# A change to a kernel

A Trainium2 kernel in raw Bass. Each change is traced through the code before it is run; then its result is given, and at the end why.

## The inputs

From the reference program:

~~~python
kernel_name = 'mk_hybrid_d2_jaxref_r4_50afb2'
~~~

The reference program's inputs, by name, type and shape:

~~~text
L0_attn_a_x: float32 [8, 1024, 256]
L0_attn_a_Wq: float32 [256, 256]
L0_attn_a_bq: float32 [256]
L0_attn_a_Wk: float32 [256, 256]
L0_attn_a_bk: float32 [256]
L0_attn_a_Wv: float32 [256, 256]
L0_attn_a_bv: float32 [256]
L0_attn_b_q_w: float32 [1024, 256]
L0_attn_b_k_w: float32 [256, 256]
L0_attn_b_v_w: float32 [256, 256]
L0_attn_b_o_w: float32 [256, 1024]
L0_attn_b_dw_r: float32 [256, 1, 7]
L0_attn_b_pw_r: float32 [256, 256]
L0_attn_b_dw_i: float32 [256, 1, 7]
L0_attn_b_pw_i: float32 [256, 256]
L0_attn_b_gate_w: float32 [256, 256]
L0_attn_b_alpha_raw: float32 [1]
L0_ffn_Wg: float32 [8, 256]
L0_ffn_W1: float32 [8, 256, 1024]
L0_ffn_b1: float32 [8, 1024]
L0_ffn_W2: float32 [8, 1024, 256]
L0_ffn_b2: float32 [8, 256]
L1_attn_a_Wq: float32 [256, 512]
L1_attn_a_Wk: float32 [256, 512]
L1_attn_a_Wv: float32 [256, 512]
L1_attn_a_Wo: float32 [512, 256]
L1_attn_b_Wqkv: float32 [768, 256]
L1_attn_b_bqkv: float32 [768]
L1_attn_b_Wout: float32 [256, 256]
L1_attn_b_bout: float32 [256]
L1_ffn_weight: float32 [256, 256]
L1_ffn_aux_weight1: float32 [256, 256]
L1_ffn_aux_weight2: float32 [256, 256]
L1_ffn_bias: float32 [256]
~~~

## The kernel

This version passes the check below. Parts that the changes do not touch are left out, as marked.

~~~python
from contextlib import ExitStack
import numpy as np
import concourse.bass as bass
from concourse import mybir
P = 128
F32 = mybir.dt.float32
BF16 = mybir.dt.bfloat16
F16 = mybir.dt.float16
F32R = mybir.dt.float32r
U32 = mybir.dt.uint32
I32 = mybir.dt.int32
ALU = mybir.AluOpType
ACT = mybir.ActivationFunctionType
AX_X = mybir.AxisListType.X
BATCH, SEQ, HID = 8, 1024, 256
HC = HID // P
TB = SEQ // P
NT = BATCH * TB
EPS = 1e-5
def past(index, least):
    return not isinstance(index, int) or index >= least
def skewed(eng, count, phases, unroll=2):
# ... lines 23 to 40 left out
    for at in range(first + blocks * unroll, count + latest):
        step(at, at % unroll)
class Chain:
    def __init__(self, eng, sem):
        self.eng, self.sem, self.n = eng, sem, 0
    def then(self, ins):
# ... lines 47 to 72 stand in the diff
        return self.ctx.enter_context(self.nc.sbuf_tensor(f"{self.tag}_{name}", shape, dt))
# ... lines 74 to 109 stand in the diff
            return ctx.enter_context(nc.sbuf_tensor(f"{tag}_{name}", shape, dt))
        def ps(name, shape, dt=F32):
            return ctx.enter_context(nc.psum_tensor(f"{tag}_{name}", shape, dt))
# ... lines 113 to 115 left out
        pre = sb("pre", [P, 4, HID])
# ... lines 117 to 120 left out
        step, var_ready, std_ready = sem("step"), sem("var_ready"), sem("std_ready")
        stored = sem("stored")
        psT_ready, xT_ready, psY_ready = sem("psT_ready"), sem("xT_ready"), sem("psY_ready")
        pre_ready, th_ready, x_ready = sem("pre_ready"), sem("th_ready"), sem("x_ready")
        with nc.Block() as block:
            @block.sync
            def _(sp):
                sp.dma_start(wc[:], R.centred_dram).then_inc(wc_loaded, 16)
                sp.dma_start(bias_all[:], bias.rearrange("(a d) -> a d", a=1).broadcast_to([P, HID])).then_inc(bias_loaded, 16)
                if out is not None:
                    for b in range(BATCH):
                        sp.wait_ge(x_ready, TB * (b + 1))
                        sp.dma_start(out[b].rearrange("(j p) d -> p j d", p=P), R.X[:, b * TB:(b + 1) * TB, :]).then_inc(stored, 16)
                    sp.wait_ge(stored, 16 * BATCH)
# ... lines 135 to 157 left out
            def _(act):
                def copy_xT(i):
                    act.wait_ge(psT_ready, i + 1)
                    if i >= RING:
                        act.wait_ge(psY_ready, i - RING + 1)
                    nc.scalar.copy(xT[:, i % RING].rearrange("p c t -> p (c t)"), psT[i % len(psT)][:, 0:HID]).then_inc(xT_ready, 1)
                def tanh(i):
                    act.wait_ge(pre_ready, i + 1)
                    if i >= 4:
                        act.wait_ge(x_ready, i - 3)
                    nc.scalar.activation(th[:, i % 4], pre[:, i % 4], ACT.Tanh).then_inc(th_ready, 1)
                std_of_var(nc, act, R, var_ready, std_ready)
                for i in range(AHEAD):
                    copy_xT(i)
                for i in range(NT):
                    if i + AHEAD < NT:
                        copy_xT(i + AHEAD)
# ... lines 175 to 181 stand in the diff
                    if i >= 4:
                        dve.wait_ge(th_ready, i - 3)
                    nc.vector.scalar_tensor_tensor(out=pre[:, i % 4], in0=psY[i % len(psY)][:, 0:HID], scalar=R.rstd[:, i:i + 1],
                                                   in1=bias_all[:], op0=ALU.mult, op1=ALU.add).then_inc(pre_ready, 1)
                def stats(i):
                    dve.wait_ge(x_ready, i + 1)
                    nc.vector.bn_stats(R.raw[:, i, :], R.X[:, i, :])
                for i in range(NT + 4):
                    if i < NT:
                        add_bias(i)
                    if out is None and i >= 4:
# ... lines 193 to 198 stand in the diff
def top_k_experts(nc, R, tag, A, C, before, with_weights=False):
    E, F, K = 8, 1024, 128
    NF = F // P
    ROUNDS = K // 8
    PAIRS = E * BATCH // 2
    PE_ = BATCH // 2
    with Stage(nc, tag) as st:
        sb, ps, sem = st.sb, st.ps, st.sem
        QUARTERS, QF = 4, NF // 2
# ... lines 208 to 227 left out
        gathered_from, summed = R.xn_dram, R.sum_dram
        w_high, w_ready, b2_ready = sem("w_high"), sem("w_ready"), sem("b2_ready")
        HALF = SEQ // 2
        ROWS = BATCH * E
        RING = 16
        with Stage(nc, tag + "r") as rt:
# ... lines 234 to 258 left out
            with nc.Block() as block:
# ... lines 260 to 396 left out
                    nc.scalar.copy(back[:, 1], ban[6][:, ROWS:P]).then_inc(r_["back_ready"], 1)
# ... lines 398 to 404 stand in the diff
                    dve.wait_ge(r_["sum_ready"], 1)
                    c.then(nc.vector.tensor_tensor(Lx[:], R.L[:], R.rstd[:, :, None].broadcast_to(by_tile), ALU.mult))
                    c.then(nc.vector.tensor_tensor(L[:], wg_sum[:, None, :].broadcast_to(by_tile), R.shift[:, :, None].broadcast_to(by_tile), ALU.mult))
                    c.then(nc.vector.tensor_tensor(L[:], L[:], Lx[:], ALU.add))
                    c.then(nc.vector.tensor_reduce(Lsum[:], L[:], AX_X, ALU.max))
                    nc.vector.tensor_tensor(Lx[:], L[:], Lsum[:, :, None].broadcast_to(by_tile), ALU.subtract).then_inc(r_["shifted"], 1)
# ... lines 411 to 413 left out
                    for h in range(2):
                        tiles = slice(h * TB // 2, (h + 1) * TB // 2)
                        ins = nc.vector.tensor_tensor(L[:].rearrange("p (j h b) e -> p h b j e", j=TB // 2, h=2)[:, h],
# ... lines 417 to 438 left out
                    c.then(nc.vector.tensor_tensor(first, ban[4][:, 0:ROWS], back[:, 0], ALU.is_ge))
# ... lines 440 to 442 left out
                    c.then(nc.vector.tensor_tensor(gap, ban[6][:, 0:ROWS], back[:, 1], ALU.subtract))
                    c.then(nc.vector.tensor_tensor(chosen, gap, first, ALU.mult))
# ... lines 445 to 450 stand in the diff
                            pool.wait_ge(stored[i // 4 % PARTS], 16 * (i // RING))
                        nc.gpsimd.tensor_scalar(xn[:, i % RING], R.X[:, i, :], R.rstd[:, i:i + 1], R.shift[:, i:i + 1],
                                                ALU.mult, ALU.add).then_inc(r_["pool_xn"], 1)
                    mine = [i for i in range(NT) if shared_out(i)]
                    for i in mine[:12]:
                        normalize(i)
                    for q in range(QUARTERS):
                        pool.wait_ge(w_high, q + 1)
                        if q == QUARTERS - 1:
                            nc.gpsimd.tensor_copy(b2[:, 0], b2_raw[:]).then_inc(b2_ready, PE_)
                        nc.gpsimd.tensor_tensor(w_parts[:, 0, 1, q], w_raw[:, q], w_parts[:, 0, 0, q].bitcast(F32), ALU.subtract
                                                ).then_inc(w_ready, 1)
                    for i in mine[12:]:
                        normalize(i)
        gate_g = gate[:].rearrange("p e b -> p (e b)")
# ... lines 466 to 480 stand in the diff
            rows_ready, x_turned, xT_ready, up_done, h_ready = (ex.sem("rows_ready"), ex.sem("x_turned"), ex.sem("xT_ready"),
                                                               ex.sem("up_done"), ex.sem("h_ready"))
            x_high, h_low = ex.sem("x_high"), ex.sem("h_low")
            PARTS = ((0, 0), (0, 1), (1, 0))
            down_done, pre_ready, y_ready, turns = (ex.sem("down_done"), ex.sem("pre_ready"), ex.sem("y_ready"),
                                                     [ex.sem("turns0"), ex.sem("turns1")])
            with nc.Block() as block:
                @block.sync
                def _(sp):
                    with sp.Fori(1, E) as e:
# ... lines 491 to 500 stand in the diff
                        pair = rows[:, s, :]
                        if past(t, 2):
                            pool.wait_ge(x_turned, t - 1)
                        if past(t, U):
                            for u in range(2):
                                b = 2 * (s % PE_) + u
                                pool.wait_ge(scattered[b], 4 * (t - s % PE_) - 16 + scattered_before)
# ... lines 508 to 517 left out
                    def scatter(t, s):
# ... lines 519 to 522 left out
                        for u in range(2):
                            b = 2 * (s % PE_) + u
# ... lines 525 to 533 stand in the diff
                        pe.wait_ge(fetched[s % 4], 8 * (t - s % 4) + 32 + fetched_before)
# ... lines 535 to 600 left out
                def _(dve):
# ... lines 602 to 623 left out
                    def split_h(t, s):
# ... lines 625 to 628 left out
                    def add_b2(t, s):
                        for u in range(2):
# ... lines 631 to 636 left out
                            nc.vector.tensor_tensor(pre[:, u], by[u][:, 0:HID], b2[:, s // PE_], ALU.add).then_inc(pre_ready, 1)
                    def weigh(t, s):
                        for u in range(2):
                            dve.wait_ge(pre_ready, 2 * t + u + 1)
                            if past(t, 2):
                                b = 2 * ((s - 2) % PE_) + u
                                dve.wait_ge(scattered[b], 4 * (t - 2 - (s - 2) % PE_) + 16 + scattered_before)
# ... lines 644 to 655 stand in the diff
    FROM = (LOW, CH // 2 + LOW)
    CB = SEQ // CH
    TAPS = 7
    HEADS, KV, HD, E = 16, 4, 64, 8
    PRS = HEADS // 2
    T = CB * LOW
    ON_PE = (HC - 1, 1)
    PAIRS = [(c, r) for c in range(HC) for r in range(2)]
# ... lines 664 to 669 left out
    with Stage(nc, "sp") as st:
        sb, ps, sem = st.sb, st.ps, st.sem
# ... lines 672 to 677 left out
        XK = sb("XK", [P, 2, HC, G, 2, STEPS, 2 * LOW])
# ... lines 679 to 688 left out
        late = sb("late", [P, 26 * HID])
        def part(n, count=4):
# ... lines 691 to 701 left out
        for name, to in (("gate_w", gwT), ("q_w", qwT), ("k_w", None), ("v_w", vwT), ("pw_r", pwT[0]), ("pw_i", pwT[1]), ("o_w", owT)):
            src = A[f"L0_attn_b_{name}"]
            rows, cols = src.shape
# ... lines 705 to 708 left out
        for n, (src, staged, to) in enumerate(jobs):
            rows, cols = src.shape
            places = [(c, r) for c in range(cols // P) for r in range(rows // P)]
            for k in range(0, len(places), 4):
                blocks.append((n, [staged[:, r, c * P:(c + 1) * P] for c, r in places[k:k + 4]], k * P))
        NBLOCK = len(blocks)
        def by_act(n):
            return n % 2 == 0
# ... lines 717 to 722 stand in the diff
        alpha_exp, alpha_ready, alpha_step = (sem(n) for n in "alpha_exp alpha_ready alpha_step".split())
        xn_ready, xp_ready, f_done, f_ready = (sem(n) for n in "xn_ready xp_ready f_done f_ready".split())
        z_done, g_ready, g_stored = (sem(n) for n in "z_done g_ready g_stored".split())
        gx_in = [sem(f"gx_in{s}") for s in range(STEPS)]
        XL_ready, q_done, k_done, v_done, q_ready, k_ready, v_ready = (
            sem(n) for n in "XL_ready q_done k_done v_done q_ready k_ready v_ready".split())
# ... lines 729 to 735 stand in the diff
            return G * u + k
        def chunks(b):
            return slice(b % SLOTS * CB, (b % SLOTS + 1) * CB)
# ... lines 739 to 741 left out
        with nc.Block() as block:
            @block.sync
            def _(sp):
                sp.dma_start(dft[:], C["dft"]).then_inc(c_loaded, 16)
                for r, name in enumerate(("dw_r", "dw_i")):
                    sp.dma_start(dw[:, :, r, :], A[f"L0_attn_b_{name}"].rearrange("(c p) a k -> p c (a k)", p=P)).then_inc(c_loaded, 16)
                sp.dma_start(alpha[:], A["L0_attn_b_alpha_raw"].rearrange("(a b) -> a b", a=1).broadcast_to([P, 1])).then_inc(alpha_loaded, 16)
                for n, (src, staged, _) in enumerate(jobs):
                    sp.dma_start(staged, src.rearrange("(r p) c -> p r c", p=P)).then_inc(w_loaded[n], 16)
# ... lines 751 to 756 stand in the diff
                        sp.dma_start(R.gate_dram[b * CB:(b + 1) * CB, :], g[:]).then_inc(g_stored, 16)
                        sp.wait_ge(g_stored, 16 * (b + 1))
                        for s in range(STEPS):
                            if b >= 1:
                                sp.wait_ge(H_ready, G * (STEPS * (b - 1) + s + 1))
# ... lines 762 to 768 left out
# ... lines 769 to 776 stand in the diff
# ... lines 777 to 988 left out
# ... lines 989 to 995 stand in the diff
                    nc.scalar.activation(xn[:, i % 4], R.X[:, i, :], ACT.Identity, scale=R.rstd[:, i:i + 1], bias=R.shift[:, i:i + 1]
                                         ).then_inc(xn_ready, 1)
                def add_normal(i):
                    act.wait_ge(xn_ready, i + 1)
                    nc.scalar.activation(R.X[:, i, :], R.X[:, i, :], ACT.Identity, scale=R.diff[:, i:i + 1], bias=R.shift[:, i:i + 1]
# ... lines 1001 to 1074 left out
                def copy_weights(n):
# ... lines 1076 to 1081 left out
                    else:
                        for u in range(2):
                            ins = nc.scalar.copy(kwd[:, :, :, u, :].rearrange("p c k d -> p (c k) d"), src.rearrange("p (k d) -> p k d", d=HD))
# ... lines 1085 to 1095 left out
                    add_normal(i)
# ... lines 1097 to 1102 stand in the diff
                    if b >= 1:
# ... lines 1104 to 1147 left out
                copy_logits(LAST - 1)
# ... lines 1149 to 1156 stand in the diff
                    m = b * TB // 2 + n
# ... lines 1158 to 1165 left out
                def low_part(b):
# ... lines 1167 to 1171 left out
                    for r in range(2):
                        for c in range(HC):
                            ins = nc.vector.tensor_copy(XL[:, b % 2, c, r].rearrange("p (n f) -> p n f", f=LOW)[:, :, r:],
# ... lines 1175 to 1208 left out
                def close(u):
                    s = u % STEPS
                    dve.wait_ge(gx_in[s], 16 * 4 * (u // STEPS + 1))
                    if u >= 1:
                        dve.wait_ge(Y_done, u)
                    for k in range(G):
                        dve.wait_ge(H_done, G * u + k + 1)
                        nc.vector.scalar_tensor_tensor(out=H[:, k], in0=gx[:, s, k], scalar=1.0, in1=yb[k][:, 0:HID],
                                                       op0=ALU.add, op1=ALU.mult).then_inc(H_ready, 1)
# ... lines 1218 to 1226 left out
                def copy_weights(n):
# ... lines 1228 to 1233 left out
                    else:
                        for u in range(2):
                            ins = nc.vector.tensor_copy(kwd[:, :, :, u, :].rearrange("p c k d -> p (c k) d"), src.rearrange("p (k d) -> p k d", d=HD))
# ... lines 1237 to 1239 left out
                c_alpha.then(nc.vector.tensor_scalar(alpha[:], alpha[:], 1.0, None, ALU.add))
                nc.vector.reciprocal(alpha[:], alpha[:]).then_inc(alpha_ready, 1)
# ... lines 1242 to 1244 left out
                    low_part(b)
# ... lines 1246 to 1254 stand in the diff
                        convolve(u + 1)
# ... lines 1256 to 1276 left out
            def _(pool):
                nc.gpsimd.memset(wgT[:], 0.0).then_inc(wg_zeroed, 1)
                nc.gpsimd.memset(gel[:], 0.0).then_inc(gel_zeroed, 1)
                nc.gpsimd.tensor_scalar(minus[:], R.ident[:], -1.0, None, ALU.mult).then_inc(minus_ready, 1)
                pool.wait_ge(c_loaded, 48)
                for tap in range(TAPS):
# ... lines 1283 to 1288 stand in the diff
                    pool.wait_ge(f_ready, (b + 1) * TB // 2)
                    if b >= 2:
                        pool.wait_ge(A_done, b - 1)
                    for c in range(HC):
                        for k in range(G):
                            for r in range(2):
                                for t in range(STEPS):
                                    first = b % SLOTS * CB + 2 * (G * t + k)
                                    ins = nc.gpsimd.tensor_copy(XK[:, b % 2, c, k, r, t].rearrange("p (h f) -> p h f", f=LOW)[:, :, r:],
                                                                XF[:, c, first:first + 2, r * CH // 2 + r:r * CH // 2 + LOW])
                    ins.then_inc(XK_ready, 1)
def second_order_attention(nc, R, A, C):
    H, DK = 16, 32
    HG = 4
    UT = H // HG
    NU = NT * UT
    DECAY = 0.99 ** P
    with Stage(nc, "so") as st:
        sb, ps, sem = st.sb, st.ps, st.sem
# ... lines 1308 to 1317 left out
        U, Ug = sb("U", [P, 2, P]), sb("Ug", [P, 2, P])
        WT, OT = sb("WT", [P, 2, P]), sb("OT", [P, 2 * UT, P])
        compact, state = sb("compact", [P, UT, 3, DK]), sb("state", [P, UT, 3, HG, DK])
        rows4 = ps("rows", (P, HG, 512))
        bU, bC, bX, bJ = (ps(f"bank{n}") for n in "UCXJ")
        names = """loaded step var_ready std_ready scaled xn_ready xT_done xT_ready QT_done QT_ready KT_done KT_ready V_done V_ready
# ... lines 1324 to 1329 stand in the diff
            return tile(t) % TB != 0
# ... lines 1331 to 1341 left out
        with nc.Block() as block:
            @block.sync
            def _(sp):
                for n, name in enumerate("qkv"):
                    sp.dma_start(w[:, n], A[f"L1_attn_a_W{name}"].rearrange("(c p) d -> p c d", p=P)).then_inc(s_["loaded"], 16)
# ... lines 1347 to 1352 stand in the diff
                    return slice(h * DK, (h + 1) * DK)
# ... lines 1354 to 1454 left out
                        pe.wait_ge(s_["x_ready"], tile(t))
# ... lines 1456 to 1466 left out
                for t in range(NU + 2):
# ... lines 1468 to 1503 left out
                    if 1 <= t <= NU and updates(t - 1):
# ... lines 1505 to 1511 stand in the diff
                    nc.scalar.copy(xnT[:], bJ[:, 0:HID]).then_inc(s_["xT_ready"], 1)
# ... lines 1513 to 1554 left out
                copy_xT(0)
# ... lines 1556 to 1561 stand in the diff
                        copy_WT(t - 1)
# ... lines 1563 to 1575 left out
                    if phase == 3 and i + 1 < NT:
# ... lines 1577 to 1583 stand in the diff
                    dve.wait_ge(s_["S_done"], updates_to(t))
                    new = bX[:, HID:HID + 3 * DK].rearrange("p (m v) -> p m v", m=3)
                    old = compact[:, t % UT]
                    if carries(t):
                        dve.wait_ge(s_["state_ready"], updates_to(t - UT))
                        ins = nc.vector.scalar_tensor_tensor(out=old, in0=old, scalar=DECAY, in1=new, op0=ALU.mult, op1=ALU.add)
                    else:
                        if tile(t) >= TB:
                            dve.wait_ge(s_["state_ready"], updates_to(t - UT))
                        ins = nc.vector.tensor_copy(old, new)
# ... lines 1594 to 1607 left out
                def residual(i):
                    dve.wait_ge(s_["out_done"], i + 1)
                    nc.vector.tensor_tensor(R.X[:, i, :], R.X[:, i, :], bX[:, 0:HID], ALU.add).then_inc(s_["x_ready"], 1)
                def stats(i):
                    dve.wait_ge(s_["x_ready"], i + 1)
                    nc.vector.bn_stats(R.raw[:, i, :], R.X[:, i, :])
                for t in range(NU + 3):
                    if 2 <= t < NU + 2 and updates(t - 2):
# ... lines 1616 to 1621 stand in the diff
                        residual(tile(t) - 1)
                    if t % UT == 2 and UT < t:
                        stats(tile(t) - 1)
            @block.gpsimd
# ... lines 1626 to 1632 stand in the diff
                                            ALU.mult, ALU.add).then_inc(s_["xn_ready"], 1)
# ... lines 1634 to 1663 left out
def window_attention(nc, R, A, C):
# ... lines 1665 to 1667 left out
    EDGE = WIN // 2
    ROWS = 32
# ... lines 1670 to 1673 left out
    ITEMS = 16
# ... lines 1675 to 1682 left out
    with Stage(nc, "wa") as st:
        sb, sem = st.sb, st.sem
# ... lines 1685 to 1697 left out
        S, probT = sb("S", [P, 2, SET, SPAN]), sb("probT", [P, 2, SET, 2, P])
# ... lines 1699 to 1704 left out
        s_ = {n: sem(n) for n in names}
        def item_tiles(k):
            return {0: (0, 1), 1: (2, 3), 6: (4, 5), 7: (6, 7)}[k]
        with nc.Block() as block:
            @block.sync
            def _(sp):
                sp.dma_start(wT[:], R.qkvT_dram).then_inc(s_["qkv_loaded"], 16)
                sp.dma_start(woT[:], R.outT_dram).then_inc(s_["out_loaded"], 16)
                sp.dma_start(bqk[:], A["L1_attn_b_bqkv"][0:2 * HID].rearrange("(c p) -> p c", p=P),
                             allow_slow_non_contiguous=True).then_inc(s_["loaded"], 16)
                sp.dma_start(bv_all[:], A["L1_attn_b_bqkv"][2 * HID:3 * HID].rearrange("(a d) -> a d", a=1).broadcast_to([P, HID])
                             ).then_inc(s_["loaded"], 16)
                sp.dma_start(bo_all[:], A["L1_attn_b_bout"].rearrange("(a d) -> a d", a=1).broadcast_to([P, HID])).then_inc(s_["loaded"], 16)
                sp.dma_start(band[:], C["band"]).then_inc(s_["loaded"], 16)
                sp.dma_start(pick[:], C["pick16"]).then_inc(s_["loaded"], 16)
            @block.gpsimd
            def _(pool):
                nc.gpsimd.memset(KT[:, :, :, 0:EDGE], 0.0).then_inc(s_["zeroed"], 1)
                nc.gpsimd.memset(KT[:, :, :, PADDED - EDGE:PADDED], 0.0).then_inc(s_["zeroed"], 1)
# ... lines 1724 to 1729 stand in the diff
                    if i >= 4:
# ... lines 1731 to 1733 left out
                    nc.gpsimd.tensor_scalar(xn[:, i % 4], R.X[:, i, :], R.rstd[:, i:i + 1], R.shift[:, i:i + 1],
                                            ALU.mult, ALU.add).then_inc(s_["xn_ready"], 1)
# ... lines 1736 to 1752 left out
                    nc.gpsimd.tensor_tensor(R.X[:, i, :], R.X[:, i, :], y[:, i % 2], ALU.add).then_inc(s_["x_ready"], 1)
# ... lines 1754 to 1884 left out
            def _(act):
# ... lines 1886 to 1911 left out
                for n in range(SETS + 3):
# ... lines 1913 to 1917 left out
                    if n + ITEMS < PROJECTED:
# ... lines 1919 to 1925 stand in the diff
                def item(p):
# ... lines 1927 to 1931 left out
                    if k < 12:
# ... lines 1933 to 1940 left out
                        ins = nc.vector.tensor_scalar(to, of[:], bqk[:, e:e + 1], None, ALU.add)
# ... lines 1942 to 1985 left out
                def stats(i):
# ... lines 1987 to 1992 left out
                for n in range(SETS + 5):
# ... lines 1994 to 2007 left out
# ... lines 2008 to 2015 stand in the diff
# ... lines 2016 to 2018 left out
    with ExitStack() as ctx:
        def sb(name, shape, dt=F32):
            return ctx.enter_context(nc.sbuf_tensor(f"la_{name}", shape, dt))
        def ps(name, shape, dt=F32):
            return ctx.enter_context(nc.psum_tensor(f"la_{name}", shape, dt))
        w = sb("w", [P, 3, HC, HID])
        G = sb("G", [P, HC, HID])
# ... lines 2026 to 2033 left out
        S = sb("S", [P, 4, P])
# ... lines 2035 to 2043 left out
        wg_sum, before, centre = sb("wg_sum", [P, E]), sb("before", [P, NT, E]), sb("centre", [P, NT, E])
        x_loaded = [sem(f"x_loaded{b}") for b in range(BATCH)]
        loaded, w_done, w_ready = sem("loaded"), sem("w_done"), sem("w_ready")
        step, counted, var_ready, std_ready, scaled = sem("step"), sem("counted"), sem("var_ready"), sem("std_ready"), sem("scaled")
        xn_ready, xT_done, xT_ready = sem("xn_ready"), sem("xT_done"), sem("xT_ready")
        z_done, v_done, z_ready, v_ready, mask_ready = sem("z_done"), sem("v_done"), sem("z_ready"), sem("v_ready"), sem("mask_ready")
        S_done, masked, prob_ready = sem("S_done"), sem("masked"), sem("prob_ready")
# ... lines 2051 to 2057 stand in the diff
            def _(sp):
                def load_x(b):
                    sp.dma_start(R.X[:, b * TB:(b + 1) * TB, :], source[b].rearrange("(j p) d -> p j d", p=P)).then_inc(x_loaded[b], 16)
                load_x(0)
                for n, name in enumerate("qkv"):
                    sp.dma_start(w[:, n], A[f"L0_attn_a_W{name}"].rearrange("(c p) d -> p c d", p=P)).then_inc(loaded, 16)
                for n, name in enumerate("qkv"):
                    sp.dma_start(bqk[:, 2 * n:2 * n + 2], A[f"L0_attn_a_b{name}"].rearrange("(c p) -> p c", p=P),
                                 allow_slow_non_contiguous=True).then_inc(loaded, 16)
                sp.dma_start(bv_all[:, 0:HID], A["L0_attn_a_bv"].rearrange("(a d) -> a d", a=1).broadcast_to([P, HID])).then_inc(loaded, 16)
                sp.dma_start(mask[:], C["group_mask"]).then_inc(loaded, 16)
                sp.dma_start(wg_rows[:], A["L0_ffn_Wg"]).then_inc(loaded, 16)
                for b in range(1, BATCH):
                    load_x(b)
                for b in range(BATCH):
# ... lines 2073 to 2079 stand in the diff
                for h in range(HC):
# ... lines 2081 to 2218 left out
                def variances(g):
                    a, b = GROUPS[g]
                    dve.wait_ge(counted, b)
                    raw, mean, var, diff = R.raw[:, a:b], R.mean[:, a:b], R.var[:, a:b], R.diff[:, a:b]
                    c.then(nc.vector.tensor_tensor(mean, raw[:, :, 1], raw[:, :, 4], ALU.add))
                    c.then(nc.vector.tensor_tensor(diff, raw[:, :, 1], raw[:, :, 4], ALU.subtract))
                    c.then(nc.vector.tensor_tensor(var, raw[:, :, 2], raw[:, :, 5], ALU.add))
                    c.then(nc.vector.tensor_tensor(diff, diff, diff, ALU.mult))
                    c.then(nc.vector.tensor_scalar(diff, diff, 0.25, EPS, ALU.mult, ALU.add))
                    c.then(nc.vector.scalar_tensor_tensor(out=var, in0=var, scalar=1.0 / HID, in1=diff, op0=ALU.mult, op1=ALU.add))
                    nc.vector.tensor_scalar(mean, mean, -0.5, None, ALU.mult).then_inc(var_ready, 1)
                def scales(g):
                    a, b = GROUPS[g]
                    dve.wait_ge(std_ready, g + 1)
                    c.then(nc.vector.reciprocal(R.rstd[:, a:b], R.var[:, a:b]))
                    nc.vector.tensor_tensor(R.shift[:, a:b], R.mean[:, a:b], R.rstd[:, a:b], ALU.mult).then_inc(scaled, 1)
# ... lines 2235 to 2330 left out
                            centres(g)
# ... lines 2332 to 2337 stand in the diff
        def sb(name, shape, dt=F32):
# ... lines 2339 to 2344 stand in the diff
        R.mean, R.var, R.rstd = sb("mean", [P, NT]), sb("var", [P, NT]), sb("rstd", [P, NT])
        R.shift, R.diff = sb("shift", [P, NT]), sb("diff", [P, NT])
        R.ident = sb("ident", [P, P])
        R.turnstile = sb("turnstile", [1, 1])
        R.L = sb("L", [P, NT, 8])
# ... lines 2350 to 2352 left out
            def _(pool):
                nc.gpsimd.memset(R.ident[:], 0.0).then_inc(made, 1)
                pool.wait_ge(made, 1)
                nc.gpsimd.affine_select(out=R.ident[:], in_=R.ident[:], compare_op=ALU.not_equal, fill=1.0,
                                        base=0, pattern=[[-1, P]], channel_multiplier=1)
        R.xn_dram = nc.dram_tensor("xn_dram", (BATCH * SEQ, HID), F32).ap()
        R.sum_dram = nc.dram_tensor("sum_dram", (BATCH * SEQ, HID), F32).ap()
        R.qkvT_dram = nc.dram_tensor("qkvT_dram", (P, HC, 3 * HID), F32).ap()
# ... lines 2361 to 2374 stand in the diff
    n, f = np.arange(64), np.arange(33)
# ... lines 2376 to 2437 left out
~~~

## The check

Each version is built for the chip and then run in the instruction-level simulator with its race detector on. The run must end, and the outputs must be finite and agree with the reference within bounds. A version can fail by a data race, a semaphore race, a deadlock, NaN or inf, wrong values, a read of memory that it has not written, or a refusal by the build. The simulator fills memory that was never written with NaN and refuses most reads of bytes that still belong to an earlier tile.

## Change 1, to the kernel above

~~~diff
--- before.py
+++ after.py
@@ -47,26 +47,35 @@
         ins.then_inc(self.sem, 1)
         self.n += 1
         self.eng.wait_ge(self.sem, self.n)
-def layernorm_scales(nc, dve, act_side, R, step, var_ready, std_ready):
-    raw, mean, var, rstd, shift, diff = R.raw, R.mean, R.var, R.rstd, R.shift, R.diff
+def variances(nc, c, R, var_ready, tiles=slice(0, NT)):
+    raw, mean, var, diff = R.raw[:, tiles], R.mean[:, tiles], R.var[:, tiles], R.diff[:, tiles]
+    c.then(nc.vector.tensor_tensor(mean, raw[:, :, 1], raw[:, :, 4], ALU.add))
+    c.then(nc.vector.tensor_tensor(diff, raw[:, :, 1], raw[:, :, 4], ALU.subtract))
+    c.then(nc.vector.tensor_tensor(var, raw[:, :, 2], raw[:, :, 5], ALU.add))
+    c.then(nc.vector.tensor_tensor(diff, diff, diff, ALU.mult))
+    c.then(nc.vector.tensor_scalar(diff, diff, 0.25, EPS, ALU.mult, ALU.add))
+    c.then(nc.vector.scalar_tensor_tensor(out=var, in0=var, scalar=1.0 / HID, in1=diff, op0=ALU.mult, op1=ALU.add))
+    nc.vector.tensor_scalar(mean, mean, -0.5, None, ALU.mult).then_inc(var_ready, 1)
+def scales(nc, c, R, tiles=slice(0, NT)):
+    c.then(nc.vector.reciprocal(R.rstd[:, tiles], R.var[:, tiles]))
+    c.then(nc.vector.tensor_tensor(R.shift[:, tiles], R.mean[:, tiles], R.rstd[:, tiles], ALU.mult))
+def layernorm_scales(nc, dve, R, step, var_ready, std_ready, tiles=slice(0, NT)):
     c = Chain(dve, step)
-    c.then(nc.vector.tensor_tensor(mean[:], raw[:, :, 1], raw[:, :, 4], ALU.add))
-    c.then(nc.vector.tensor_tensor(diff[:], raw[:, :, 1], raw[:, :, 4], ALU.subtract))
-    c.then(nc.vector.tensor_tensor(var[:], raw[:, :, 2], raw[:, :, 5], ALU.add))
-    c.then(nc.vector.tensor_tensor(diff[:], diff[:], diff[:], ALU.mult))
-    c.then(nc.vector.tensor_scalar(diff[:], diff[:], 0.25, EPS, ALU.mult, ALU.add))
-    c.then(nc.vector.scalar_tensor_tensor(out=var[:], in0=var[:], scalar=1.0 / HID, in1=diff[:],
-                                          op0=ALU.mult, op1=ALU.add))
-    nc.vector.tensor_scalar(mean[:], mean[:], -0.5, None, ALU.mult).then_inc(var_ready, 1)
+    variances(nc, c, R, var_ready, tiles)
     dve.wait_ge(std_ready, 1)
-    c.then(nc.vector.reciprocal(rstd[:], var[:]))
-    c.then(nc.vector.tensor_tensor(shift[:], mean[:], rstd[:], ALU.mult))
-def std_of_var(nc, act, R, var_ready, std_ready):
-    act.wait_ge(var_ready, 1)
-    nc.scalar.activation(R.var[:], R.var[:], ACT.Sqrt).then_inc(std_ready, 1)
+    scales(nc, c, R, tiles)
+    return c
+def std_of_var(nc, act, R, var_ready, std_ready, tiles=slice(0, NT), count=1):
+    act.wait_ge(var_ready, count)
+    nc.scalar.activation(R.var[:, tiles], R.var[:, tiles], ACT.Sqrt).then_inc(std_ready, 1)
+def fetch_result(sp, R, b, before):
+    sp.wait_ge(R.scattered[b], (before + 1) * 16 * 8)
+    sp.dma_start(R.X[:, b * TB:(b + 1) * TB, :],
+                 R.sum_dram[b * SEQ:(b + 1) * SEQ, :].rearrange("(j p) d -> p j d", p=P)).then_inc(R.row_back[b], 16)
 class Stage:
+    finished, cleared = [], []
     def __init__(self, nc, tag):
-        self.nc, self.tag, self.ctx, self.sems = nc, tag, ExitStack(), []
+        self.nc, self.tag, self.ctx, self.sem_ctx, self.sems = nc, tag, ExitStack(), ExitStack(), []
     def __enter__(self):
         return self
     def sb(self, name, shape, dt=F32):
@@ -74,36 +83,25 @@
     def ps(self, name, shape=(P, 512), dt=F32):
         return self.ctx.enter_context(self.nc.psum_tensor(f"{self.tag}_{name}", list(shape), dt))
     def sem(self, name):
-        self.sems.append(self.ctx.enter_context(self.nc.semaphore(f"{self.tag}_{name}")))
+        self.sems.append(self.sem_ctx.enter_context(self.nc.semaphore(f"{self.tag}_{name}")))
         return self.sems[-1]
+    @staticmethod
+    def clear_finished(eng):
+        for sems, sem_ctx in Stage.finished:
+            for s in sems:
+                eng.sem_clear(s)
+            Stage.cleared.append(sem_ctx)
+        Stage.finished.clear()
     def __exit__(self, *error):
-        if not error[0] and self.sems:
-            with self.nc.Block() as block:
-                @block.gpsimd
-                def _(pool):
-                    for s in self.sems:
-                        pool.sem_clear(s)
+        for sem_ctx in Stage.cleared:
+            sem_ctx.close()
+        Stage.cleared.clear()
+        Stage.finished.append((self.sems, self.sem_ctx))
         return self.ctx.__exit__(*error)
-def reload_x(nc, R, tag, source):
-    with Stage(nc, tag) as st:
-        loaded = [st.sem(f"loaded{b}") for b in range(BATCH)]
-        with nc.Block() as block:
-            @block.sync
-            def _(sp):
-                for b in range(BATCH):
-                    sp.dma_start(R.X[:, b * TB:(b + 1) * TB, :],
-                                 source[b * SEQ:(b + 1) * SEQ, :].rearrange("(j p) d -> p j d", p=P)).then_inc(loaded[b], 16)
-            @block.vector
-            def _(dve):
-                for b in range(BATCH):
-                    dve.wait_ge(loaded[b], 16)
-                    for j in range(TB):
-                        nc.vector.bn_stats(R.raw[:, b * TB + j, :], R.X[:, b * TB + j, :])
 def row_of(tensor, i):
     return tensor[:, bass.ds(i, 1), :].rearrange("p a b -> p (a b)")
 def tanh_ffn(nc, R, tag, sem_, bias, out=None):
-    def sem(name):
-        return sem_(f"{tag}_{name}")
+    sem = sem_
     RING, AHEAD = 4, 4
     with ExitStack() as ctx:
         def sb(name, shape, dt=F32):
@@ -175,7 +173,7 @@
                     tanh(i)
             @block.vector
             def _(dve):
-                layernorm_scales(nc, dve, None, R, step, var_ready, std_ready)
+                layernorm_scales(nc, dve, R, step, var_ready, std_ready)
                 dve.wait_ge(bias_loaded, 16)
                 def add_bias(i):
                     dve.wait_ge(psY_ready, i + 1)
@@ -193,6 +191,7 @@
                         stats(i - 4)
             @block.gpsimd
             def _(pool):
+                Stage.clear_finished(pool)
                 for i in range(NT):
                     pool.wait_ge(th_ready, i + 1)
                     nc.gpsimd.tensor_tensor(R.X[:, i, :], R.X[:, i, :], th[:, i % 4], ALU.add).then_inc(x_ready, 1)
@@ -398,7 +397,7 @@
                 @block.vector
                 def _(dve):
                     nc.vector.memset(ones[:], 1.0).then_inc(r_["ones_ready"], 1)
-                    layernorm_scales(nc, dve, None, R, r_["step"], r_["var_ready"], r_["std_ready"])
+                    layernorm_scales(nc, dve, R, r_["step"], r_["var_ready"], r_["std_ready"])
                     nc.vector.memset(R.turnstile[:], 0.0).then_inc(r_["scaled"], 1)
                     c = Chain(dve, r_["softmax_step"])
                     by_tile = [P, NT, E]
@@ -445,6 +444,7 @@
                     nc.vector.tensor_tensor(index[:].rearrange("p e b -> p b e"), by_expert(chosen), by_expert(back[:, 1]), ALU.add)
                 @block.gpsimd
                 def _(pool):
+                    Stage.clear_finished(pool)
                     pool.wait_ge(r_["scaled"], 1)
                     def normalize(i):
                         if i >= RING:
@@ -466,15 +466,14 @@
         index_g = index[:].rearrange("p e b -> p (e b)")
         with Stage(nc, tag + "e") as ex:
             U = 2 * PE_
-            rows = ex.sb("rows", [P, U, 2], U32)
+            rows, y = R.rows, R.y
             ex_in, exT = ex.sb("ex_in", [P, 2, 2, HID]), ex.sb("exT", [P, 2, 2, HC, 2 * P], F32R)
             h = ex.sb("h", [P, 4, 2 * P])
             hT = ex.sb("hT", [P, 2, 2, NF, 2 * P], F32R)
-            pre, y = ex.sb("pre", [P, 2, HID]), ex.sb("y", [P, 2, 2, HID])
+            pre = ex.sb("pre", [P, 2, HID])
             turn = ex.sb("turn", [P, 2], U32)
             bias = ex.sb("bias", [P, 2, NF])
             bias_ready = ex.sem("bias_ready")
-            row_back = [ex.sem(f"row_back{b}") for b in range(BATCH)]
             bx, bh, by = ban[0], ban[1:5], ban[6:8]
             fetched_before, scattered_before = before * PAIRS // 4 * 32, before * E * 16
             fetched, scattered = R.fetched, R.scattered
@@ -491,10 +490,8 @@
                         for q in range(QUARTERS):
                             sp.wait_ge(w_ready, QUARTERS * (e - 1) + q + 1)
                             load_quarter(sp, e, q)
-                    for b in range(BATCH):
-                        sp.wait_ge(scattered[b], 16 * E + scattered_before)
-                        sp.dma_start(R.X[:, b * TB:(b + 1) * TB, :],
-                                     summed[b * SEQ:(b + 1) * SEQ, :].rearrange("(j p) d -> p j d", p=P)).then_inc(row_back[b], 16)
+                    for b in range(BATCH - 2):
+                        fetch_result(sp, R, b, before)
                 @block.gpsimd
                 def _(pool):
                     def fetch(t, s):
@@ -525,9 +522,8 @@
                             nc.gpsimd.indirect_dma_start(out=summed, out_offset=bass.IndirectOffsetOnAxis(ap=rows[:, s, u:u + 1], axis=0),
                                                          in_=y[:, s % 2, u, :], in_offset=None, compute_op=ALU.add
                                                          ).then_inc(scattered[b], 16)
+                    pool.wait_ge(R.x_out, 16 * BATCH * (before + 1))
                     skewed(pool, PAIRS, [(0, fetch), (3, scatter)], unroll=U)
-                    for b in range(BATCH):
-                        pool.wait_ge(scattered[b], 16 * E + scattered_before)
                 @block.tensor
                 def _(pe):
                     def turn_x(t, s):
@@ -644,12 +640,13 @@
                             nc.vector.tensor_scalar(y[:, s % 2, u], pre[:, u], gate_g[:, bass.ds(2 * t + u, 1)], None, ALU.mult
                                                     ).then_inc(y_ready, 1)
                     def stats(t, s):
-                        if isinstance(t, int) and t >= PAIRS - PE_:
+                        if isinstance(t, int) and PAIRS - PE_ <= t < PAIRS - 2:
                             for b in (2 * (s % PE_), 2 * (s % PE_) + 1):
-                                dve.wait_ge(row_back[b], 16)
+                                dve.wait_ge(R.row_back[b], 16 * (before + 1))
                                 for j in range(TB):
                                     nc.vector.bn_stats(R.raw[:, b * TB + j, :], R.X[:, b * TB + j, :])
-                    skewed(dve, PAIRS, [(3, split_xT), (4, split_h), (5, add_b2), (5, weigh), (0, split_w), (8, stats)], unroll=U)
+                    Stage.clear_finished(dve)
+                    skewed(dve, PAIRS, [(3, split_xT), (4, split_h), (5, add_b2), (5, weigh), (0, split_w), (7, stats)], unroll=U)
 def spectral_attention(nc, R, A, C):
     CH, LOW, SLOTS, STEPS, G = 64, 4, 3, 2, 4
     BINS = (CH // 2 + 1 - LOW, CH // 2 - LOW)
@@ -717,6 +714,7 @@
         w_loaded = [sem(f"w_loaded{n}") for n in range(len(jobs))]
         c_loaded, k_loaded, wg_loaded, alpha_loaded = sem("c_loaded"), sem("k_loaded"), sem("wg_loaded"), sem("alpha_loaded")
         step, var_ready, std_ready, scaled = sem("step"), sem("var_ready"), sem("std_ready"), sem("scaled")
+        FIRST, REST = slice(0, NT // 2), slice(NT // 2, NT)
         w_turned, w_act, w_dve, wg_turned, wg_ready = (sem(n) for n in "w_turned w_act w_dve wg_turned wg_ready".split())
         diag_ready, minus_ready, wg_zeroed, gel_zeroed = (sem(n) for n in "diag_ready minus_ready wg_zeroed gel_zeroed".split())
         XL_zeroed, XK_zeroed, XK_ready = sem("XL_zeroed"), sem("XK_zeroed"), sem("XK_ready")
@@ -729,7 +727,7 @@
         S_done, soft, shifted, exped, prob_ready = (sem(n) for n in "S_done soft shifted exped prob_ready".split())
         pT_done, pT_ready, o_done, o_ready, A_done, A_ready = (sem(n) for n in "pT_done pT_ready o_done o_ready A_done A_ready".split())
         taps, acc_ready, c_done, gel_dve, gel_pe = (sem(n) for n in "taps acc_ready c_done gel_dve gel_pe".split())
-        H_done, H_ready, Y_done, x_ready, x_out = (sem(n) for n in "H_done H_ready Y_done x_ready x_out".split())
+        H_done, H_ready, Y_done, x_ready = (sem(n) for n in "H_done H_ready Y_done x_ready".split())
         XT_done, xT_ready, L_done, L_copied, LT_done, L_ready = (sem(n) for n in "XT_done xT_ready L_done L_copied LT_done L_ready".split())
         LAST = BATCH * STEPS
         def tile_of(u, k):
@@ -751,6 +749,8 @@
                 for to, name in ((mask[:], "chunk_mask"), (inv_high[:], "inv_high"), (inv_low[:], "inv_low")):
                     sp.dma_start(to, C[name]).then_inc(k_loaded, 16)
                 sp.dma_start(wg_rows[:], A["L0_ffn_Wg"]).then_inc(wg_loaded, 16)
+                for b in range(BATCH - 2, BATCH):
+                    fetch_result(sp, R, b, 0)
                 for b in range(BATCH + 1):
                     if b < BATCH:
                         sp.wait_ge(g_ready, b + 1)
@@ -769,8 +769,7 @@
                     if b >= 1:
                         sp.wait_ge(x_ready, TB * b)
                         sp.dma_start(R.sum_dram[(b - 1) * SEQ:b * SEQ, :].rearrange("(j p) d -> p j d", p=P),
-                                     R.X[:, (b - 1) * TB:b * TB, :]).then_inc(x_out, 16)
-                sp.wait_ge(x_out, 16 * BATCH)
+                                     R.X[:, (b - 1) * TB:b * TB, :]).then_inc(R.x_out, 16)
             @block.tensor
             def _(pe):
                 def transform(b, n):
@@ -989,7 +988,7 @@
                 turn_logits(LAST - 1)
             @block.scalar
             def _(act):
-                std_of_var(nc, act, R, var_ready, std_ready)
+                std_of_var(nc, act, R, var_ready, std_ready, FIRST)
                 def normalize(i):
                     if i >= 4:
                         act.wait_ge(f_done, i // 2 - 1)
@@ -1097,6 +1096,10 @@
                 for b in range(-1, BATCH):
                     u = STEPS * b
                     attend, read = b + 1 < BATCH, b + 2 < BATCH
+                    if b == 0:
+                        std_of_var(nc, act, R, var_ready, std_ready, REST, 2)
+                    if b == 2:
+                        act.wait_ge(scaled, 2)
                     if b >= 0 and read:
                         for j in range(4):
                             normalize((b + 2) * TB + j)
@@ -1149,8 +1152,8 @@
                 place_logits(LAST - 1)
             @block.vector
             def _(dve):
-                layernorm_scales(nc, dve, None, R, step, var_ready, std_ready)
-                nc.vector.tensor_scalar(R.diff[:], R.rstd[:], 1.0, None, ALU.add).then_inc(scaled, 1)
+                c = layernorm_scales(nc, dve, R, step, var_ready, std_ready, FIRST)
+                nc.vector.tensor_scalar(R.diff[:, FIRST], R.rstd[:, FIRST], 1.0, None, ALU.add).then_inc(scaled, 1)
                 nc.vector.memset(XL[:], 0.0).then_inc(XL_zeroed, 1)
                 c_soft = Chain(dve, soft)
                 def copy_spectrum(b, n):
@@ -1246,9 +1249,19 @@
                 for n in range(1, NBLOCK, 2):
                     copy_weights(n)
                 dve.wait_ge(c_loaded, 48)
+                for b in range(BATCH // 2, BATCH):
+                    dve.wait_ge(R.row_back[b], 16)
+                    for j in range(TB):
+                        ins = nc.vector.bn_stats(R.raw[:, b * TB + j, :], R.X[:, b * TB + j, :])
+                c.then(ins)
+                variances(nc, c, R, var_ready, REST)
                 for b in range(-1, BATCH):
                     u = STEPS * b
                     attend, read = b + 1 < BATCH, b + 2 < BATCH
+                    if b == 1:
+                        dve.wait_ge(std_ready, 2)
+                        scales(nc, c, R, REST)
+                        nc.vector.tensor_scalar(R.diff[:, REST], R.rstd[:, REST], 1.0, None, ALU.add).then_inc(scaled, 1)
                     if attend:
                         shift_scores(b + 1)
                     else:
@@ -1283,6 +1296,7 @@
                     c, r = ON_PE
                     ins = nc.gpsimd.tensor_scalar(diag[:, tap], R.ident[:], dw[:, c, r, tap:tap + 1], None, ALU.mult)
                 ins.then_inc(diag_ready, 1)
+                Stage.clear_finished(pool)
                 nc.gpsimd.memset(XK[:], 0.0).then_inc(XK_zeroed, 1)
                 pool.wait_ge(XK_zeroed, 1)
                 for b in range(BATCH):
@@ -1324,6 +1338,8 @@
                    QTg_ready KTg_ready row_done AB_ready PT_ready turned K_ready KQe_ready U_done U_ready Ug_ready C_done WT_ready
                    W_turned W_ready O_done O_ready S_done S_ready state_ready out_done x_ready""".split()
         s_ = {n: sem(n) for n in names}
+        FIRST, REST = slice(0, NT // 2), slice(NT // 2, NT)
+        STATS_AT = 4 * UT
         def tile(t):
             return t // UT
         def carries(t):
@@ -1347,6 +1363,8 @@
                 sp.dma_start(wo[:], A["L1_attn_a_Wo"].rearrange("(u p) d -> p u d", p=P)).then_inc(s_["loaded"], 16)
                 for to, name in ((masks[:, 0], "upper"), (masks[:, 1], "lower"), (decay_t[:], "decay_t"), (to_end[:], "to_end"), (head[:], "head")):
                     sp.dma_start(to, C[name]).then_inc(s_["loaded"], 16)
+                for b in range(BATCH - 2, BATCH):
+                    fetch_result(sp, R, b, 1)
             @block.tensor
             def _(pe):
                 def head_rows(h):
@@ -1505,7 +1523,7 @@
                         state_products(t - 1)
             @block.scalar
             def _(act):
-                std_of_var(nc, act, R, s_["var_ready"], s_["std_ready"])
+                std_of_var(nc, act, R, s_["var_ready"], s_["std_ready"], FIRST)
                 act.wait_ge(s_["loaded"], 9 * 16)
                 def copy_xT(i):
                     act.wait_ge(s_["xT_done"], i + 1)
@@ -1556,6 +1574,8 @@
                 copy_turned(QT, "QT_done", "QT_ready", 0)
                 copy_turned(KT, "KT_done", "KT_ready", 0)
                 for t in range(NU + 2):
+                    if t == STATS_AT + NT // 2 + 1:
+                        std_of_var(nc, act, R, s_["var_ready"], s_["std_ready"], REST, 2)
                     if 1 <= t <= NU:
                         copy_U(t - 1)
                     if 1 <= t <= NU:
@@ -1577,7 +1597,7 @@
                         copy_turned(KT, "KT_done", "KT_ready", i + 1)
             @block.vector
             def _(dve):
-                layernorm_scales(nc, dve, None, R, s_["step"], s_["var_ready"], s_["std_ready"])
+                c = layernorm_scales(nc, dve, R, s_["step"], s_["var_ready"], s_["std_ready"], FIRST)
                 nc.vector.memset(R.turnstile[:], 0.0).then_inc(s_["scaled"], 1)
                 dve.wait_ge(s_["loaded"], 9 * 16)
                 def update(t):
@@ -1616,6 +1636,18 @@
                         update(t - 2)
                     if t < NU:
                         mask_AB(t)
+                    if STATS_AT <= t < STATS_AT + NT // 2:
+                        late = t - STATS_AT + NT // 2
+                        dve.wait_ge(R.row_back[late // TB], 32)
+                        ins = nc.vector.bn_stats(R.raw[:, late, :], R.X[:, late, :])
+                        if late == NT - 1:
+                            c.then(ins)
+                    if t == STATS_AT + NT // 2:
+                        variances(nc, c, R, s_["var_ready"], REST)
+                    if t == STATS_AT + NT // 2 + 2:
+                        dve.wait_ge(s_["std_ready"], 2)
+                        scales(nc, c, R, REST)
+                        nc.vector.memset(R.turnstile[:], 0.0).then_inc(s_["scaled"], 1)
                     if 1 <= t <= NU:
                         mask_P(t - 1)
                     if t % UT == 1 and UT < t <= NU + 1:
@@ -1626,7 +1658,10 @@
             def _(pool):
                 pool.wait_ge(s_["loaded"], 9 * 16)
                 pool.wait_ge(s_["scaled"], 1)
+                Stage.clear_finished(pool)
                 def normalize(i):
+                    if i == NT // 2:
+                        pool.wait_ge(s_["scaled"], 2)
                     if i >= 1:
                         pool.wait_ge(s_["xT_done"], i)
                     nc.gpsimd.tensor_scalar(xn[:], R.X[:, i, :], R.rstd[:, i:i + 1], R.shift[:, i:i + 1],
@@ -1724,6 +1759,7 @@
                 nc.gpsimd.memset(xnT[:, :, 0:EDGE], 0.0).then_inc(s_["zeroed"], 1)
                 nc.gpsimd.memset(xnT[:, :, PADDED - EDGE:PADDED], 0.0).then_inc(s_["zeroed"], 1)
                 nc.gpsimd.memset(V[:, 1], 0.0).then_inc(s_["V_zeroed"], 1)
+                Stage.clear_finished(pool)
                 pool.wait_ge(s_["loaded"], 5 * 16)
                 pool.wait_ge(s_["scaled"], 1)
                 def normalize(i):
@@ -1919,7 +1955,7 @@
                         item(n + ITEMS)
             @block.vector
             def _(dve):
-                layernorm_scales(nc, dve, None, R, s_["step"], s_["var_ready"], s_["std_ready"])
+                layernorm_scales(nc, dve, R, s_["step"], s_["var_ready"], s_["std_ready"])
                 nc.vector.memset(R.turnstile[:], 0.0).then_inc(s_["scaled"], 1)
                 nc.vector.memset(V[:, 0], 0.0).then_inc(s_["V_zeroed"], 1)
                 dve.wait_ge(s_["loaded"], 5 * 16)
@@ -2008,8 +2044,7 @@
                     if n % 2 == 1 and n >= 5:
                         stats((n - 5) // 2)
 def local_attention(nc, R, A, C, sem_):
-    def sem(name):
-        return sem_(f"la_{name}")
+    sem = sem_
     E = 8
     ROW, RAW = HID + E, HID + E + 1
     WIDE = RAW + E
@@ -2051,7 +2086,7 @@
         pT_done, pT_ready, o_done = sem("pT_done"), sem("pT_ready"), sem("o_done")
         share_ready, x_ready = sem("share_ready"), sem("x_ready")
         ones_ready, cleared, wg_ready = sem("ones_ready"), sem("cleared"), sem("wg_ready")
-        before_ready, centre_ready, L_ready, x_out = sem("before_ready"), sem("centre_ready"), sem("L_ready"), sem("x_out")
+        before_ready, centre_ready, L_ready, x_out = sem("before_ready"), sem("centre_ready"), sem("L_ready"), R.x_out
         source = A["L0_attn_a_x"]
         with nc.Block() as block:
             @block.sync
@@ -2073,7 +2108,6 @@
                     sp.wait_ge(x_ready, TB * (b + 1))
                     sp.dma_start(R.sum_dram[b * SEQ:(b + 1) * SEQ, :].rearrange("(j p) d -> p j d", p=P),
                                  R.X[:, b * TB:(b + 1) * TB, :]).then_inc(x_out, 16)
-                sp.wait_ge(x_out, 16 * BATCH)
             @block.tensor
             def _(pe):
                 pe.wait_ge(loaded, 9 * 16)
@@ -2332,6 +2366,8 @@
 class Resident:
     pass
 def hybrid_kernel(nc, A, C, out):
+    Stage.finished.clear()
+    Stage.cleared.clear()
     with ExitStack() as ctx:
         def sem(name):
             return ctx.enter_context(nc.semaphore(name))
@@ -2339,6 +2375,9 @@
             return ctx.enter_context(nc.sbuf_tensor(name, shape, dt))
         R = Resident()
         R.fetched = [sem(f"fetched{n}") for n in range(4)]
+        R.row_back = [sem(f"row_back{b}") for b in range(BATCH)]
+        R.x_out = sem("x_out")
+        R.rows, R.y = sb("rows", [P, BATCH, 2], U32), sb("y", [P, 2, 2, HID])
         R.scattered = [sem(f"scattered{b}") for b in range(BATCH)]
         R.X = sb("X", [P, NT, HID])
         R.raw = sb("raw", [P, NT, 6])
@@ -2361,14 +2400,17 @@
         R.outT_dram = nc.dram_tensor("outT_dram", (P, HC, HID), F32).ap()
         R.centred_dram = nc.dram_tensor("centred_dram", (P, HC, HID), F32).ap()
         R.gate_dram = nc.dram_tensor("gate_dram", (P, HID), F32).ap()
-        local_attention(nc, R, A, C, sem)
+        with Stage(nc, "la") as la:
+            local_attention(nc, R, A, C, la.sem)
         top_k_experts(nc, R, "m2", A, C, 0)
         spectral_attention(nc, R, A, C)
         top_k_experts(nc, R, "m4", A, C, 1, True)
         second_order_attention(nc, R, A, C)
-        tanh_ffn(nc, R, "t6", sem, A["L1_ffn_bias"])
+        with Stage(nc, "t6") as t6:
+            tanh_ffn(nc, R, "t6", t6.sem, A["L1_ffn_bias"])
         window_attention(nc, R, A, C)
-        tanh_ffn(nc, R, "t8", sem, A["L1_ffn_bias"], out)
+        with Stage(nc, "t8") as t8:
+            tanh_ffn(nc, R, "t8", t8.sem, A["L1_ffn_bias"], out)
 def shape_constants():
     token = np.arange(P)
     same = (token[:, None] // 64) == (token[None, :] // 64)
~~~

### Trace

1. The diff in order.
   - `layernorm_scales` splits into `variances`/`scales` over `tiles` and returns its `Chain`; `std_of_var` takes `tiles` and `count`.
   - `fetch_result` waits `R.scattered[b]` and loads `R.X` from `sum_dram`, incrementing `R.row_back[b]`.
   - `Stage` keeps semaphores past exit; `clear_finished` clears them in a later block. `reload_x` goes.
   - `rows` and `y` become resident; expert stages fetch batches 0 to 5 and drop the final `scattered` waits. Pool gains an `x_out` wait; `stats` runs at offset 7 for two pairs.
   - Spectral and second-order stages fetch batches 6 and 7 and take statistics in `FIRST`/`REST` halves.
   - `la`, `t6`, `t8` become Stages; the `x_out` end waits go.

2. Semaphore lifetime: can a semaphore be reused before its clear? `la` exits into `finished`. `m2r` allocates other semaphores; its Pool clears those of `la`, and the exit of `m2r` closes their context. `finished` is then [m2r]. DVE clears it in `m2e`, and the exit frees it; `finished` becomes [m2e], then [m2e, m2]. Spectral's Pool clears both. Then `sp` is cleared in `m4r`, `m4r` in `m4e`, `m4e` and `m4` in `so`, `so` in `t6`, `t6` in `wa`, `wa` in `t8`. Each clear is in a block later than the last use and before the close. The set of `t8` stays uncleared, as its semaphores did before. No reuse precedes a clear.

3. Can a DMA still increment a semaphore being cleared? The DMAs now left running at block ends use `R.x_out` and `R.row_back`, which no Stage owns. In `la`, 3+3+1+1+1 = 9 loads match the 9*16 wait. In `t6`, weight and bias loads are awaited for use, and the stores that raise `stored` exist only with `out`. On the printed lines no straggler exists.

4. `x_out`: `la` issues eight stores, 128; spectral issues eight for b = 1..8, reaching 256. Pool waits `16 * BATCH * (before + 1)`, that is 128 and 256, before any scatter. Does an `R.X` store race a writer? The expert routing stage reads `R.X`; the next write is `fetch_result`, which waits for scatters issued after that Pool wait. So both `sum_dram` and `R.X` are ordered after the stores.

5. Late scatters read `rows` and `y` with no final `scattered` wait on Pool. Both are resident, so a later allocation cannot take their bytes. `rows` is [P, 8, 2] and U = 2*4 = 8, so it fits. In `m4e` the first trips (t < 8 for rows, t < 2 for `y`) have no wait on the older scatters. Sync awaited `scattered[0..5]` at 128 in `m2e` and `[6,7]` in spectral, and these precede `m4e` across block ends. Closed.

6. Expert `stats`: PAIRS = 32, so t = 28 and 29 serve batches 0,1 and 2,3. With offset 7 they run at 35 and 36. At 35 DVE has already done `weigh` for t = 28 at step 33; Pool scatters t = 28 at its step 31 in program order. At 36 `weigh(31)` is listed before `stats`. Sync fetches 0 to 5 in order, so batch 3 needs only t = 29. No cycle. The lines of `skewed` that choose `first` are left out; the tail from step 35 on must be integers, and the printed tail ends at `count + latest` = 39 exclusive, with unroll 8. A start at 31 or 32 serves either way.

7. Spectral statistics: batches 0..3 have `raw` from `m2e`; DVE takes `range(4, 8)` with `row_back[b] >= 16`. Batches 4,5 were issued in `m2e`, 6,7 by Sync before its gate loop. Those fetches need only scatters already issued. All 64 tiles are covered. `c.then(ins)` waits the last `bn_stats`; the Trainium skill says VectorE's queue is strict FIFO, and the wait covers the visibility the same skill's VectorE page warns about.

8. Counts there: `var_ready` 1 (FIRST), 2 (REST, before the loop). ACT waits 1, then 2 at b = 0; `std_ready` goes 1, 2. DVE waits 2 at b = 1; `scaled` goes to 2. ACT waits `scaled` 2 at b = 2, right before `normalize((2+2)*8)` = tile 32, the first of REST; b = 0 and 1 normalize tiles 16..31. ACT's `var_ready` wait at b = 0 is for work DVE did before its loop, and DVE at b = 1 waits for the start of ACT's b = 0. No cycle appears. REST columns of `var`, `diff`, `mean`, `rstd`, `shift` are disjoint from FIRST columns ACT reads. `scales` reads `mean`, whose unchained write carried `var_ready`, through ACT to `std_ready`: ordered.

9. Does spectral's store into `sum_dram` overrun a late fetch or scatter? The first `x_ready` follows the start of the DVE loop, which came after `row_back[4..7]`, so all fetches and scatters have landed. Batches 0..3 were awaited in `m2e`. Closed. Whether hidden lines at the same function level rebind `c` is left out; the printed `for c` of DVE lies inside `low_part`, and the other chains are `c_alpha` and `c_soft`.

10. Second-order stage: UT = 4, STATS_AT = 16. At t = 16, late = 32, batch 4; at t = 47, late = 63, batch 7; each waits `row_back` 32. Sync fetches 6,7 at `scattered` 256. t = 48 computes variances, ACT acts at 49, DVE waits at 50 and raises `scaled` to 2. Pool needs it at tile 32, around t = 128. ACT reaching 49 concerns items up to 48, which DVE has masked by then. The new `stats(i)` writes to `raw` reach tile 32 only at t = 134, well after t = 48. The second turnstile memset follows chained waits, so it publishes `shift`.

11. Legality and space: `R.raw[:, tiles]` followed by `[:, :, 1]` is the form `la` already uses. `sem_clear` on DVE is new as an engine choice; the Trainium skill names no limit on it. Residents add 64 + 4096 bytes per partition to every other stage; the total cannot be formed from the printed lines.

12. Weighing: counts and halves agree throughout, and every wait removed has a replacement at the next use. The riskiest new access is a late scatter's read of `y` and `rows`, closed by their residency and `sp.wait_ge(R.scattered[b], (before + 1) * 16 * 8)`. The remaining doubt is space and the semaphore budget in left-out lines. The forecast is that the version passes.

Verdict before the run: it passes the check (chance of passing: 77 in 100).

### Result

The version passed the check. It also gave the right result on a Trainium2 chip.

## Why change 1 passed

A near version failed with a data race:

~~~text
RaceCondition: Single-core race (core 0)
READ(raw) without proper synchronization with prior op WRITE(raw) which is DVE instruction #1178, but this READ is only synchronized with DVE instructions through #1174.
Prior Instruction I-13627 : DVE BNStats wait:S[row_back4]>=16 out=[dt.float32@raw_set+192:[[384, 128], [1, 6]]] in=[dt.float32@X_set+8192:[[16384, 128], [1, 256]]] 
Current Instruction I-13662 : DVE TensorTensor out=[dt.float32@mean_set+32:[[64, 128], [1, 32]]] in=[dt.float32@raw_set+193:[[384, 128], [6, 32]], dt.float32@raw_set+196:[[384, 128], [6, 32]]] op=AluOpType.add  update:S[sp_step]++1
~~~

From that version to this one:

~~~diff
--- before.py
+++ after.py
@@ -1253,5 +1253,6 @@
                     dve.wait_ge(R.row_back[b], 16)
                     for j in range(TB):
-                        nc.vector.bn_stats(R.raw[:, b * TB + j, :], R.X[:, b * TB + j, :])
+                        ins = nc.vector.bn_stats(R.raw[:, b * TB + j, :], R.X[:, b * TB + j, :])
+                c.then(ins)
                 variances(nc, c, R, var_ready, REST)
                 for b in range(-1, BATCH):
@@ -1639,5 +1640,7 @@
                         late = t - STATS_AT + NT // 2
                         dve.wait_ge(R.row_back[late // TB], 32)
-                        nc.vector.bn_stats(R.raw[:, late, :], R.X[:, late, :])
+                        ins = nc.vector.bn_stats(R.raw[:, late, :], R.X[:, late, :])
+                        if late == NT - 1:
+                            c.then(ins)
                     if t == STATS_AT + NT // 2:
                         variances(nc, c, R, s_["var_ready"], REST)
~~~

The tightest place is the new statistics of the second half in the spectral stage. VectorE writes `R.raw` with 32 `bn_stats` (batches 4 to 7, eight tiles each), and the next instruction, the first of `variances(nc, c, R, var_ready, REST)`, reads `raw` back. None of these writes carries an increment of its own. `c.then(ins)` puts one on the last of them and waits for it, so the in-order queue has finished all 32 before the add reads.

The near version lacks that line. Its message names the pair: a BNStats waiting `row_back4` that writes `raw_set+192`, which is the offset of tile 32's first element (32 × 6 = 192), and the TensorTensor that reads `raw_set+193` and `raw_set+196` into `mean_set+32`, synchronized only "through #1174". The rule comes from the message and from the Trainium skill's VectorE page: program order on that engine does not make a read after a write safe; a semaphore does.

The second-order stage gets the same cure at `if late == NT - 1:`. Whether it would fault without that line is not shown, since other VectorE work stands between its last `bn_stats` and `variances` and the message names only the spectral pair.

In the kernel before the change the expert stage took all statistics, and the later stage read `raw` in another block.

The trace in hindsight. The forecast was right, and step 7 decided it: "`c.then(ins)` waits the last `bn_stats`" is the line the near version lacks. Step 10 did not mention the matching `c.then(ins)` at `late == NT - 1`, an omission.

Step 10's "around t = 128" and "t = 134" are consistent with UT = 4: `stats(tile(t) - 1)` at `t % UT == 2` reaches tile 32 at t = 134.

Step 6 rested on the left-out lines of `skewed`, step 3 partly on unprinted loads, and step 11 could form no total; the pass settles that it builds and that these raise no fault in the check.

To carry over. When statistics move into the same VectorE stream that reads them a moment later, check that a wait or an explicit drain on that engine covers the last write before the read.
